# A change to a kernel

A Trainium2 kernel in raw Bass. Each change is traced through the code before it is run; then its result is given, and at the end why.

## The inputs

From the reference program:

~~~python
kernel_name = 'mk_early_fusion_d1_tok_img768_r4_b605f3'
~~~

The reference program's inputs, by name, type and shape:

~~~text
x: float32 [32, 3, 96, 96]
txt: float32 [32, 128, 192]
L0_tok_ln_gamma: float32 [3840]
L0_tok_ln_beta: float32 [3840]
L0_tok_W: float32 [192, 3840]
L0_tok_b: float32 [192]
L0_attn_w_key: float32 [512, 192]
L0_attn_w_value: float32 [512, 192]
L0_attn_w_query: float32 [512, 192]
L0_attn_w_gate: float32 [8, 192]
L0_attn_w_out: float32 [192, 512]
L0_ffn_norm_w: float32 [192]
L0_ffn_router_w: float32 [8, 192]
L0_ffn_gate_w: float32 [8, 384, 192]
L0_ffn_up_w: float32 [8, 384, 192]
L0_ffn_down_w: float32 [8, 192, 384]
~~~

## The kernel

This version passes the check below. Parts that the changes do not touch are left out, as marked.

~~~python
from contextlib import ExitStack
import concourse.bass as bass
from concourse import mybir
ALU = mybir.AluOpType
ACT = mybir.ActivationFunctionType
AX = mybir.AxisListType
F32 = mybir.dt.float32
F32R = mybir.dt.float32r
BF16 = mybir.dt.bfloat16
I32 = mybir.dt.int32
U32 = mybir.dt.uint32
P = 128
B = 32
D = 192
DH = 96
GRID = 6
NPATCH = GRID * GRID
CH = 3
PARTS = 5
PFEAT = 16 * 16 * PARTS * CH
SEQ = 164
TQ = 4
TILES = SEQ // TQ
PTILES = NPATCH // TQ
CHUNK = 16
CT_TILES = CHUNK // TQ
CHUNKS = -(-SEQ // CHUNK)
NH = 8
DK = 64
SPAD = CHUNKS * CHUNK
NE = 8
DE = 384
FC = DE // P
REGION = TILES * P + P
SLOTS = TILES * 2 + NE - 1
TAB = SLOTS + 2
D1 = P
D2 = D - P
LN_EPS = 1e-5
RMS_EPS = 1e-6
DECAY = 0.95
WRITE = 0.1
C_KEY, C_TOK = 0, CHUNKS
C_MASK = C_TOK + TILES
C_STAT = C_MASK + CHUNK
C_EXP = C_STAT + 24
C_SLOT = C_EXP + NE
C_DEST = C_SLOT + TAB
C_PAD = C_DEST + TILES
C_EPS = C_PAD + 2
C_ALL = C_EPS + 2
DROW = D + 3
TOKENS = B * SEQ
GROUP = 4
XC = D + NE
AC = XC + NE
UNITS = NE * FC // 2 + NE * 4
LN_GROUPS = ((9, 17), (17, 25), (25, 33), (33, 41), (0, 9))
XBUF = 3
class Steps:
    def __init__(self, eng, sem):
        self.eng, self.sem, self.base, self.n = eng, sem, 0, 0
    def mark(self, ins):
        self.n += 1
        return ins.then_inc(self.sem, 1)
    def wait(self):
        self.eng.wait_ge(self.sem, self.base + self.n)
    def wait_apart(self):
        self.wait()
        self.eng.nop(nofuse=True)
    def link(self, ins):
        self.mark(ins)
        self.wait()
def build(nc, x, txt, gamma, beta, W, bias, w_key, w_value, w_query, w_gate, w_out,
          norm_w, router_w, gate_w, up_w, down_w, consts, out):
    with ExitStack() as ctx:
# ... lines 77 to 79 left out
        def at(name, shape, dt, offset):
            return nc.alloc_sbuf_tensor_at(name, shape, dt, offset=offset)
        def room(nbytes):
            a = top[0]
            top[0] = a + nbytes + (-nbytes) % 32
            assert top[0] <= nc.sbuf_usable_end, top[0]
            return a
        def sb(name, shape, dt=F32):
            n = 4 if dt != BF16 else 2
            for s in shape[1:]:
                n *= s
            return at(name, shape, dt, room(n))
        def sem(name):
            return ctx.enter_context(nc.semaphore(name))
        r_w = room(NE * 3 * 2 * DE * 4 + NE * FC * 2 * D * 4)
        r_hres = room(TILES * D * 4)
        r_kv = room(2 * 2 * CHUNKS * P * 4)
        r_gh = room(2 * 2 * NH * D * 4)
        img = at("img", [P, CH, 64, 64], F32, r_w)
        imgT = at("imgT", [P, 8, 4, CH, P], F32, r_w + CH * 64 * 64 * 4)
        strip = [at(f"strip{i}", [P, CH, 4, P], F32, r_w + 98304 + 6144 * i) for i in range(2)]
        sqjunk = at("sqjunk", [P, CH, 32, 32], BF16, r_hres)
        wraw = at("wraw", [DH, 2, PFEAT], F32, r_w + 49152)
        gam = at("gam", [DH, PFEAT], F32, r_w + 49152 + 2 * PFEAT * 4)
        r_wd = r_w + NE * 3 * 2 * DE * 4
# ... lines 105 to 114 left out
        wk = at("wk", [P, 4, D], F32, r_kv)
        wq = at("wq", [P, 4, D], F32, r_kv + 3072)
        wv = at("wv", [P, 4, D], F32, r_kv + 6144)
        woraw = at("woraw", [DH, 2, NH * DK], F32, r_kv + 9216)
        woT = at("woT", [P, 4, D], F32, r_kv + 13312)
        wcT = at("wcT", [P, 24, 193], F32, r_kv)
        rw8 = at("rw8", [NE, D], F32, r_kv + 18560)
        nw8 = at("nw8", [NE, D], F32, r_kv + 19328)
        keysT = at("keysT", [DH, 2, CHUNKS, P], F32, r_kv)
        valsT = at("valsT", [DH, 2, CHUNKS, P], F32, r_kv + 2 * CHUNKS * P * 4)
        bet = at("bet", [DH, PFEAT], F32, r_hres)
        junk = at("junk", [DH, PFEAT], F32, r_hres + PFEAT * 4)
        hres = at("hres", [P, TILES * D], F32, r_hres)
        gT = at("gT", [DH, 2, NH, D], F32, r_gh)
        hT = at("hT", [DH, 2, NH, D], F32, r_gh + 2 * NH * D * 4)
# ... lines 130 to 162 left out
        colsum = sb("colsum", [DH, 2, 2])
        biasc = sb("biasc", [DH, 2])
        nwab = sb("nwab", [P, 2])
        wgT = sb("wgT", [DH, 2, NH])
        wqm = sb("wqm", [P, 4])
        rwm = sb("rwm", [NE, 1])
        rwsc = sb("rwsc", [DH, 2, NE])
        g8 = sb("g8", [NH, SPAD])
        kgate = sb("kgate", [P, CHUNKS])
# ... lines 172 to 193 left out
        vb = at("vb", [DH, 2, 2, P], F32, r_xT0)
# ... lines 195 to 205 left out
        disp = nc.dram_tensor("disp", [(NE + 1) * REGION, DROW], F32, kind="Internal").ap()
        ydram = nc.dram_tensor("ydram", [2 * TOKENS + 4 * P, D], F32, kind="Internal").ap()
        bank = [ctx.enter_context(nc.psum_tensor(f"bank{i}", [P, 512], F32)) for i in range(5)]
        pair = ctx.enter_context(nc.psum_tensor("pair", [P, 1024], F32))
        bank += [pair[:, 0:512], pair[:, 512:1024]]
        bank.append(ctx.enter_context(nc.psum_tensor("bank7", [P, 512], F32)))
        pair4 = pair[:].rearrange("p (k w) -> p k w", k=2)[:, :, 0:2 * AC].rearrange("p k (j w) -> p k j w", j=2)
        RK = 2 * AC
        s_attw, s_wraw, s_gam, s_bet, s_cst, s_par = (sem(n) for n in (
            "attn_weights_in", "patch_weights_in", "gamma_in", "beta_in", "consts_in", "params_in"))
        s_img, s_border, s_strip, s_txt, s_x0 = (sem(n) for n in ("image_in", "border_zero", "strip_ready", "text_in", "batch0_in"))
        s_rawg, s_rawd = sem("raw_gate_up_in"), sem("raw_down_in")
        s_pool = sem("pool_steps")
        s_dve, s_act = sem("dve_steps"), sem("act_steps")
        s_cons = sem("pool_constants")
        s_pg, s_eg = sem("product_mm"), sem("product_out")
        s_wprep, s_vb, s_row, s_rowout = sem("patch_weights_ready"), sem("row_lhs"), sem("row_mm"), sem("row_out")
        s_wt, s_wtout = sem("wT_mm"), sem("wT_out")
        s_it, s_itout = sem("imgT_mm"), sem("imgT_out")
        s_sq = sem("squares")
        s_pat, s_patout, s_pv, s_psd = sem("patch_mm"), sem("patch_read"), sem("patch_var"), sem("patch_std")
        s_ptok = sem("patch_tokens")
        s_v0, s_sd0, s_x0n, s_x0t, s_x0T = (sem(n) for n in ("var0", "std0", "x0_norm", "x0T_mm", "x0T_out"))
        s_wqc, s_rw8, s_h1, s_eps = sem("queries_centred"), sem("router_in"), sem("text_normed"), sem("std1_eps")
# ... lines 230 to 254 left out
        txt_q = txt.rearrange("b (n q) d -> q b n d", q=TQ)
        out_q = out.rearrange("b (n q) d -> q b n d", q=TQ)
        hres3 = hres.rearrange("p (n d) -> p n d", d=D)
        block = ctx.enter_context(nc.Block())
        def part_of(dr, s):
            return (1 if s == 0 else 3) if dr <= 0 else (4 if s == 0 else 2)
        wv5 = wraw[:].rearrange("p m (y x c) -> p m y x c", y=16, x=16)
        def pipeline(eng, step, parts, ahead, peel=0):
            first, last = -max(ahead), SLOTS - 1 - min(ahead)
            lo = -min(ahead) + (-min(ahead)) % 2 + peel
            n = (SLOTS - max(ahead) - lo) // 2
            def there(k):
                return "".join(p for p, a in zip(parts, ahead) if 0 <= k + a < SLOTS)
            for k in range(first, lo):
                step(k, k % 2, there(k))
            with eng.Fori(0, n) as i:
                for b in range(2):
                    step(2 * i + (lo + b), b)
            for k in range(lo + 2 * n, last + 1):
                step(k, k % 2, there(k))
        def nt(c):
            return min(CT_TILES, TILES - CT_TILES * c)
        def scattered(c):
            return 32 * (c // XBUF)
        def unit(n):
            k = n - NE * FC // 2
            return None if k < 0 else (k // 4, k // 2 % 2, k % 2)
        def load_results(eng, t):
            n = min(GROUP, TILES - t)
            eng.dma_start(yall[:, 2 * D * t:2 * D * (t + n)].rearrange("p (n w) -> p n w", n=n),
                          ydram[2 * P * t:2 * P * (t + n), :].rearrange("(n p k) d -> p n (k d)", p=P, k=2)
                          ).then_inc(s_yg[t // GROUP], 16)
        def store_results(eng, side):
            for t in range(0, TILES, GROUP):
                n = min(GROUP, TILES - t)
                eng.wait_ge(s_fin, t + n)
                for q in (2 * side, 2 * side + 1):
                    eng.dma_start(out_q[q][:, t:t + n, :], hres3[32 * q:32 * q + 32, t:t + n, :]).then_inc(s_out[side], 16)
        @block.sync
        def _(sp):
            sp.dma_start(wraw[:], W.rearrange("(m p) f -> p m f", p=DH)).then_inc(s_wraw, 16)
            sp.dma_start(bet[:], beta.partition_broadcast(DH)).then_inc(s_bet, 16)
            sp.dma_start(gam[:], gamma.partition_broadcast(DH)).then_inc(s_gam, 16)
            for c in range(CH):
                for ih in range(2):
                    for jh in range(2):
                        q = 32 * (2 * ih + jh)
                        r0, c0 = 8 - 8 * ih, 8 - 8 * jh
                        sp.dma_start(img[q:q + 32, c, r0:r0 + 56, c0:c0 + 56],
                                     x[:, c, 40 * ih:40 * ih + 56, 40 * jh:40 * jh + 56]).then_inc(s_img, 16)
            sp.wait_ge(s_wprep, 1)
            for q in range(TQ):
                sp.dma_start(hres3[32 * q:32 * q + 32, PTILES:TILES, :], txt_q[q]).then_inc(s_txt, 16)
            sp.wait_ge(s_it, 32)
            sp.wait_ge(s_sq, 18)
            sp.dma_start(x0[0][:], txt[0]).then_inc(s_x0, 16)
            sp.wait_ge(s_ptok, PTILES)
            for q in range(TQ):
                sp.dma_start(x0[1][PTILES * q:PTILES * q + PTILES, :],
                             hres3[32 * q:32 * q + 1, 0:PTILES, :]).then_inc(s_x0, 16)
            sp.wait_ge(s_pat, PTILES)
            sp.dma_start(raw_d1[:], down_w[:, 0:D1].rearrange("e p f -> p e f")).then_inc(s_rawd, 16)
            sp.dma_start(raw_d2[:], down_w[:, D1:D].rearrange("e p f -> p e f")).then_inc(s_rawd, 16)
# ... lines 318 to 333 left out
            def load_slot(s, b, first=False):
                if not first:
                    sp.wait_ge(s_xst, s - 1)
                    sp.wait_ge(s_dest, s - 1)
                row = sp.value_load(tab[0:1, 0, bass.ds(s, 1)], min_val=0, max_val=NE * REGION)
                sp.dma_start(xs[b][:, 0:D], disp[bass.ds(row, P), 0:D]).then_inc(s_xs[b], 16)
                sp.dma_start(xs[b][:, D:2 * P + 3], disp[bass.ds(row, P), D1:DROW]).then_inc(s_xs[b], 16)
# ... lines 341 to 354 left out
        @block.scalar
        def _(act):
            steps = Steps(act, s_act)
            act.dma_start(wk[:], w_key.rearrange("(c p) d -> p c d", p=P)).then_inc(s_attw, 16)
            act.dma_start(wq[:], w_query.rearrange("(c p) d -> p c d", p=P)).then_inc(s_attw, 16)
            act.dma_start(wv[:], w_value.rearrange("(c p) d -> p c d", p=P)).then_inc(s_attw, 16)
            act.dma_start(woraw[:], w_out.rearrange("(m p) f -> p m f", p=DH)).then_inc(s_attw, 16)
            act.dma_start(cst[:], consts).then_inc(s_cst, 16)
            act.dma_start(biasc[:], bias.rearrange("(m p) -> p m", p=DH)).then_inc(s_par, 16)
            act.dma_start(rw8[:], router_w).then_inc(s_rw8, 16)
            act.dma_start(nw8[:], norm_w.partition_broadcast(NE)).then_inc(s_rw8, 16)
            act.dma_start(nwab[:, 0:1], norm_w[0:D1].unsqueeze(1)).then_inc(s_par, 16)
            act.dma_start(nwab[0:D2, 1:2], norm_w[D1:D].unsqueeze(1)).then_inc(s_par, 16)
            for m in range(2):
                act.dma_start(wgT[:, m, :], w_gate[:, DH * m:DH * m + DH].rearrange("h p -> p h")).then_inc(s_par, 16)
            for k in range(2):
                act.wait_ge(s_pg, k + 1)
                nc.scalar.copy(woT[:, 2 * k:2 * k + 2, :], bank[k][:, 0:384]).then_inc(s_eg, 1)
            for n in range(2 * NH):
                act.wait_ge(s_pg, n + 3)
                dst = (gT if n % 2 == 0 else hT)[:, :, n // 2, :]
                nc.scalar.copy(dst, bank[n % 2][0:DH, 0:384].rearrange("p (m d) -> p m d", m=2)).then_inc(s_eg, 1)
            for g in range(12):
                act.wait_ge(s_wt, g + 1)
                nc.scalar.copy(wcT[:, 2 * g:2 * g + 2, 0:D],
                               bank[g % 2][:, 0:384].rearrange("p (k d) -> p k d", k=2)).then_inc(s_wtout, 1)
            act.wait_ge(s_border, 1)
            act.wait_ge(s_img, 16 * 12)
            act.wait_ge(s_wprep, 1)
            def squares(p):
                i, j = p // 3, p % 3
                nc.scalar.activation(sqjunk[:], img[:, :, 16 * i:16 * i + 32, 16 * j:16 * j + 32], ACT.Square,
                                     accum_out=sc[:, p:p + 1]).then_inc(s_sq, 1)
                act.wait_ge(s_sq, 2 * p + 1)
                nc.scalar.activation(sqjunk[:, :, 0:16, 0:16], img[:, :, 16 * i + 8:16 * i + 24, 16 * j + 8:16 * j + 24],
                                     ACT.Square, accum_out=sc[:, 9 + p:10 + p]).then_inc(s_sq, 1)
                act.wait_ge(s_sq, 2 * p + 2)
            for p in range(9):
                squares(p)
            def std_text(g):
                a, b = LN_GROUPS[g]
                act.wait_ge(s_v1, g + 1)
                nc.scalar.activation(std1[:, a:b], mvt[:, a:b, 1], ACT.Sqrt, bias=cst[:, C_EPS:C_EPS + 1]).then_inc(s_sd1, 1)
            def add_norm(g):
                act.wait_ge(s_r1, g + 1)
                for t in range(*LN_GROUPS[g]):
                    nc.scalar.activation(hres3[:, t, :], hres3[:, t, :], ACT.Identity, scale=a1[:, t:t + 1],
                                         bias=b1[:, t:t + 1]).then_inc(s_h1, 1)
# ... lines 403 to 423 left out
            def xT_out(c, half):
                act.wait_ge(s_t, 2 * c + half + 1)
                if c >= 2:
                    act.wait_ge(s_nu, c - 1)
                w = P * min(2, nt(c) - 2 * half)
                nc.scalar.copy(xT[c % 2][:, :, 256 * half:256 * half + w],
                               bank[1][0:DH, :].rearrange("p (m s) -> p m s", m=2)[:, :, 0:w]).then_inc(s_xT, 1)
# ... lines 431 to 437 left out
            def rows(c):
                act.wait_ge(s_rt, c + 1)
                if c >= 2:
                    act.wait_ge(s_nu, c - 1)
                nc.scalar.activation(crow[c % 2][:], bank[7][:, D:D + XC], ACT.Copy,
                                     scale=kgate[:, c:c + 1]).then_inc(s_rows, 1)
                nc.scalar.copy(arow[c % 2][:], bank[7][:, 0:D]).then_inc(s_rows, 1)
            def state_out(c):
                act.wait_ge(s_nu, c)
                nc.scalar.copy(nst[c % 2][:, :, 0:XC], bank[4][0:DH, 0:2 * XC].rearrange("p (m d) -> p m d", m=2)
                               ).then_inc(s_ns, 1)
            def std2(c):
                act.wait_ge(s_v2, c + 1)
                v = mv2[:, 0:nt(c), 1]
                nc.scalar.activation(sq[:, 0, 0:nt(c)], v, ACT.Sqrt, bias=cst[:, C_EPS:C_EPS + 1])
                nc.scalar.activation(sq[:, 1, 0:nt(c)], v, ACT.Sqrt, scale=1.0 + RMS_EPS,
                                     bias=cst[:, C_EPS + 1:C_EPS + 2]).then_inc(s_sd2, 1)
            def norm2(c):
                act.wait_ge(s_s2, c + 1)
                for j in range(nt(c)):
                    if c >= XBUF:
                        act.wait_ge(s_scat[c % XBUF][j], scattered(c))
                    nc.scalar.activation(xfd[c % XBUF][:, j, 0:D], hres3[:, 4 * c + j, :], ACT.Identity,
                                         scale=rs[:, c, 1, j:j + 1], bias=bb[:, c, 1, j:j + 1]).then_inc(s_xf, 1)
            def add_norm2(c):
                for j in range(nt(c)):
                    t = hres3[:, 4 * c + j, :]
                    nc.scalar.activation(t, t, ACT.Identity, scale=a2[:, c, j:j + 1],
                                         bias=bb[:, c, 0, j:j + 1]).then_inc(s_upd, 1)
# ... lines 467 to 523 left out
            store_results(act, 1)
        @block.gpsimd
        def _(pool):
            pool.memset(ident[:], 0.0).then_inc(s_pool, 1)
            pool.memset(onesb[:], 1.0).then_inc(s_pool, 1)
            pool.memset(ltri[:], 1.0).then_inc(s_pool, 1)
            pool.wait_ge(s_pool, 3)
            pool.affine_select(out=ident[:], in_=ident[:], compare_op=ALU.not_equal, fill=1.0, base=0,
                               pattern=[[-1, P]], channel_multiplier=1)
            pool.affine_select(out=ltri[:], in_=ltri[:], compare_op=ALU.is_gt, fill=0.0, base=0,
                               pattern=[[1, P]], channel_multiplier=-1).then_inc(s_cons, 1)
            pool.wait_ge(s_img, 16 * 12)
            pool.wait_ge(s_border, 1)
            for r in range(8):
                if r >= 2:
                    pool.wait_ge(s_it, 4 * (r - 1))
                for c in range(CH):
                    ins = pool.tensor_copy(strip[r % 2][:, c].rearrange("p m (y x) -> p m y x", y=8),
                                           img[:, c, 8 * r:8 * r + 8, :].rearrange("p y (m x) -> p m y x", m=4))
                ins.then_inc(s_strip, 1)
            def scatter(c):
                pool.wait_ge(s_pos, c + 1)
                for j in range(nt(c)):
                    pool.wait_ge(s_xf, 4 * c + j + 1)
                    pool.nop(nofuse=True)
                    for k in range(2):
                        pool.indirect_dma_start(disp, bass.IndirectOffsetOnAxis(
                            ap=posu[c % XBUF][:, 2 * j + k:2 * j + k + 1], axis=0), xfd[c % XBUF][:, j, :], None
                            ).then_inc(s_scat[c % XBUF][j], 16)
            for c in range(CHUNKS):
                scatter(c)
            def store(k, b):
                pool.wait_ge(s_y, k + 1)
                pool.tensor_copy(dnow[b][:], dest[:, bass.ds(k, 1)]).then_inc(s_dnow, 1)
                pool.wait_ge(s_dnow, k + 1)
                pool.nop(nofuse=True)
                pool.indirect_dma_start(ydram, bass.IndirectOffsetOnAxis(ap=dnow[b][:], axis=0),
                                        ysb[b][:], None).then_inc(s_ys[b], 16)
            with pool.Fori(0, SLOTS // 2) as i:
                for b in range(2):
                    store(2 * i + b, b)
            if SLOTS % 2:
                store(SLOTS - 1, 0)
        @block.tensor
        def _(pe):
            pe.wait_ge(s_cons, 1)
            pe.wait_ge(s_attw, 64)
            for k in range(4):
                for m in range(2):
                    ins = pe.transpose(bank[k // 2][:, 192 * (k % 2) + DH * m:192 * (k % 2) + DH * m + DH],
                                       woraw[:, m, P * k:P * k + P], ident[0:DH, 0:DH])
                if k % 2:
                    ins.then_inc(s_pg, 1)
            pe.wait_ge(s_wqc, 1)
            for n in range(2 * NH):
                h, o = n // 2, 64 * (n // 2 % 2)
                pe.wait_ge(s_eg, n + 1 if n else 2)
                lhs, rhs = (wk, wq) if n % 2 == 0 else (wv, woT)
                for m in range(2):
                    ins = pe.matmul(bank[n % 2][0:DH, D * m:D * m + D], lhs[o:o + 64, h // 2, DH * m:DH * m + DH],
                                    rhs[o:o + 64, h // 2, :], start=True, stop=True)
                ins.then_inc(s_pg, 1)
            pe.wait_ge(s_wprep, 1)
            for g in range(12):
                if g == 0:
                    pe.wait_ge(s_eg, 2 + 2 * NH)
                if g >= 2:
                    pe.wait_ge(s_wtout, g - 1)
                for kk in range(2):
# ... lines 593 to 606 left out
                                   ident[0:NE, 0:NE])
            ins.then_inc(s_row, 1)
            def img_t(g):
                if g >= 2:
                    pe.wait_ge(s_itout, g - 1)
                r, m = g // 4, g % 4
                pe.wait_ge(s_strip, r + 1)
                for c in range(CH):
                    ins = pe.transpose(bank[3 + g % 2][:, P * c:P * c + P], strip[r % 2][:, c, m, :], ident[:])
                ins.then_inc(s_it, 1)
            def patch(p):
                i, j = p // 3, p % 3
                pe.wait_ge(s_itout, min(32, 8 * i + 16))
                if p == 0:
                    pe.wait_ge(s_wtout, 12 + 1)
                if p >= 2:
                    pe.wait_ge(s_patout, p - 1)
                for k in range(24):
                    dr, s, c = k // 6, k // 3 % 2, k % 3
                    ins = pe.matmul(bank[5 + p % 2][:, 0:193], imgT[:, 2 * i + dr, j + s, c, :], wcT[:, k, :],
                                    start=(k == 0), stop=(k == 23))
                ins.then_inc(s_pat, 1)
# ... lines 629 to 677 left out
            def scores(c):
                w = P * nt(c)
                pe.wait_ge(s_xT, 2 * c + (nt(c) + 1) // 2)
                if c:
                    pe.wait_ge(s_sm, c)
                for m in range(2):
                    ins = pe.matmul(bank[0][:, 0:w], keysT[:, m, c, :], xT[c % 2][:, m, 0:w], start=(m == 0), stop=(m == 1))
                ins.then_inc(s_sc, 1)
            def past(c, j):
                o = bank[5 + j // 2][:, AC * (j % 2):AC * (j % 2) + AC]
                for m in range(2):
                    pe.matmul(o, xT[c % 2][:, m, P * j:P * j + P], nst[c % 2][:, m, :], start=(m == 0), stop=False)
            def present(c, j):
                o = bank[5 + j // 2][:, AC * (j % 2):AC * (j % 2) + XC]
                return pe.matmul(o, sm[:, P * j:P * j + P], crow[c % 2][:], start=False, stop=True)
            def ranks(c):
                pe.wait_ge(s_e, c + 1)
                o = bank[6][:, RK:RK + NE * nt(c)]
                pe.matmul(o, ltri[:], eb[:, :, 1:1 + nt(c)], start=True, stop=False)
                pe.matmul(o, onesb[:], ecs[:, :, 0:nt(c)], start=False, stop=True).then_inc(s_pf, 1)
            def state(c):
                pe.wait_ge(s_ns, c + 1)
                for m in range(2):
                    ins = pe.matmul(bank[4][0:DH, XC * m:XC * m + XC], arow[c % 2][:, DH * m:DH * m + DH], crow[c % 2][:],
                                    start=False, stop=True, skip_group_check=True)
                ins.then_inc(s_nu, 1)
# ... lines 704 to 826 left out
        @block.vector
        def _(v):
            st = Steps(v, s_dve)
            for ih in range(2):
                v.memset(img[64 * ih:64 * ih + 64, :, 56 * ih:56 * ih + 8, :], 0.0)
                for jh in range(2):
                    a, r0 = 64 * ih + 32 * jh, 8 - 8 * ih
                    ins = v.memset(img[a:a + 32, :, r0:r0 + 56, 56 * jh:56 * jh + 8], 0.0)
            ins.then_inc(s_border, 1)
            v.wait_ge(s_wraw, 16)
            v.wait_ge(s_bet, 16)
            for m in range(2):
                st.link(v.tensor_tensor_reduce(junk[:], wraw[:, m, :], bet[:], 1.0, 0.0, ALU.mult, ALU.add,
                                               colsum[:, 1, m:m + 1]))
            v.wait_ge(s_gam, 16)
            for m in range(2):
                if m:
                    v.wait_ge(s_attw, 64)
                    st.link(v.tensor_reduce(wqm[:], wq[:], AX.X, ALU.add))
                    st.link(v.tensor_scalar(wqm[:], wqm[:], 1.0 / D, None, ALU.mult))
                    v.tensor_tensor(wq[:], wq[:], wqm[:].unsqueeze(2).to_broadcast([P, 4, D]), ALU.subtract).then_inc(s_wqc, 1)
                st.link(v.tensor_tensor_reduce(wraw[:, m, :], wraw[:, m, :], gam[:], 1.0, 0.0, ALU.mult, ALU.add,
                                               colsum[:, 0, m:m + 1]))
            for m in range(2):
                for dr in range(2):
                    for s in range(2):
                        px, ox = (8, 0) if s == 0 else (0, 8)
                        y0 = 8 * ((dr + 1) % 2)
                        k = CH * part_of(dr, s)
                        dst = wv5[:, m, y0:y0 + 8, px:px + 8, k:k + CH]
                        st.mark(v.tensor_tensor(dst, dst, wv5[:, m, 8 * dr:8 * dr + 8, ox:ox + 8, 0:CH], ALU.add))
            v.wait_ge(s_par, 16 * 5)
            st.mark(v.tensor_tensor(colsum[:, 1, :], colsum[:, 1, :], biasc[:], ALU.add))
            st.wait()
            v.memset(vb[:], 1.0).then_inc(s_wprep, 1)
            v.wait_ge(s_wprep, 1)
            for k in range(2):
                for m in range(2):
                    st.mark(v.tensor_scalar(vb[:, k, m, :], vb[:, k, m, :], colsum[:, k, m:m + 1], None, ALU.mult))
            st.wait()
            v.wait_ge(s_rw8, 32)
            st.link(v.tensor_tensor(rw8[:], rw8[:], nw8[:], ALU.mult))
            st.link(v.tensor_reduce(rwm[:], rw8[:], AX.X, ALU.add))
# ... lines 870 to 877 left out
            for i in range(2):
                st.mark(v.memset(nst[i][:], 0.0))
            st.mark(v.memset(zrow[:], 0.0))
            v.memset(ecs[:], 0.0).then_inc(s_vb, 1)
            st.wait()
            v.wait_ge(s_row, 1)
            st.mark(v.tensor_copy(sumwb[:], bank[2][:, 0:D]))
# ... lines 885 to 888 left out
            v.tensor_copy(rwsc[:], router).then_inc(s_ns, 1)
            v.wait_ge(s_cst, 16)
            st.mark(v.tensor_copy(zrow[:, D + 1:DROW], cst[:, C_PAD:C_PAD + 2]))
            v.wait_ge(s_wt, 12)
            v.tensor_copy(wcT[:, :, D:D + 1], cst[:, C_STAT:C_STAT + 24].unsqueeze(2)).then_inc(s_wtout, 1)
            def img_out(g):
                v.wait_ge(s_it, g + 1)
                v.tensor_copy(imgT[:, g // 4, g % 4, :, :],
                              bank[3 + g % 2][:, 0:CH * P].rearrange("p (c t) -> p c t", c=CH)).then_inc(s_itout, 1)
            def patch_out(p):
                i, j = p // 3, p % 3
                acc = bank[5 + p % 2]
                mean, var, q, rs = (sd2[:, 25 + k:26 + k] for k in range(4))
                v.wait_ge(s_pat, p + 1)
                v.wait_ge(s_sq, 18)
                st.mark(v.tensor_scalar(mean, acc[:, D:D + 1], -1.0 / PFEAT, None, ALU.mult))
                st.link(v.tensor_tensor(var, sc[:, p:p + 1], sc[:, 9 + p:10 + p], ALU.add))
                st.link(v.tensor_tensor(q, mean, mean, ALU.mult))
                st.link(v.tensor_scalar(var, var, 1.0 / PFEAT, LN_EPS, ALU.mult, ALU.add))
                v.tensor_tensor(sd2[:, 16 + p:17 + p], var, q, ALU.subtract).then_inc(s_pv, 1)
                t = tmp[p % 2]
                v.scalar_tensor_tensor(out=t[:], in0=sumwb[:], scalar=mean, in1=acc[:, 0:D],
                                       op0=ALU.mult, op1=ALU.add).then_inc(s_patout, 1)
                v.wait_ge(s_patout, p + 1)
                v.wait_ge(s_psd, p + 1)
                st.link(v.reciprocal(rs, sd2[:, p:p + 1]))
                for q4 in range(4):
                    tt = GRID * (3 * (q4 // 2) + i) + 3 * (q4 % 2) + j
                    a, o = 32 * q4, 32 * (tt % TQ)
                    ins = v.scalar_tensor_tensor(out=hres3[o:o + 32, tt // TQ, :], in0=t[a:a + 32, :],
                                                 scalar=rs[a:a + 32, :], in1=constb[a:a + 32, :],
                                                 op0=ALU.mult, op1=ALU.add)
                ins.then_inc(s_ptok, 1)
            def stats1(g):
                a, b = LN_GROUPS[g]
                if g == 0:
                    v.wait_ge(s_txt, 64)
                if g == 4:
                    v.wait_ge(s_ptok, PTILES)
                for t in range(a, b):
                    st.mark(v.bn_stats(stats[:, t - a, :], hres3[:, t, :]))
                st.wait_apart()
                for t in range(a, b - 1):
                    st.mark(v.bn_aggr(mvt[:, t, :], stats[:, t - a, :]))
                v.bn_aggr(mvt[:, b - 1, :], stats[:, b - 1 - a, :]).then_inc(s_v1, 1)
# ... lines 934 to 941 left out
                                       op0=ALU.mult, op1=ALU.mult).then_inc(s_r1, 1)
                st.link(v.reciprocal(den1[:, a:b], den1[:, a:b]))
                st.mark(v.tensor_tensor(aD[:, a:b], den1[:, a:b], cst[:, C_TOK + a:C_TOK + b], ALU.mult))
            for g in range(16):
                img_out(g)
            for i in range(3):
                for j in range(3):
# ... lines 949 to 991 left out
            def mask(c):
                w = P * nt(c)
                v.wait_ge(s_sc, c + 1)
                v.tensor_tensor(sm[:, 0:w].rearrange("p (t b) -> p t b", b=B),
                                bank[0][:, 0:w].rearrange("p (t b) -> p t b", b=B),
                                cst[:, C_MASK:C_MASK + TQ * nt(c)].unsqueeze(2).to_broadcast([P, TQ * nt(c), B]),
                                ALU.mult).then_inc(s_sm, 1)
            def residual(c):
                for j in range(nt(c)):
                    n = 4 * c + j
                    if j % 2 == 0:
                        v.wait_ge(s_o, 2 * c + j // 2 + 1)
                    v.scalar_tensor_tensor(out=hres3[:, n, :], in0=pair4[:, j // 2, j % 2, 0:D], scalar=aD[:, n:n + 1],
                                           in1=hres3[:, n, :], op0=ALU.mult, op1=ALU.add).then_inc(s_h2, 1)
            def sums(c):
                a, b = -(-nt(c) // 2), min(2, nt(c))
                zz = z[:, 0:nt(c), :].rearrange("p (k j) e -> p k j e", k=a)
                st.link(v.tensor_tensor(zz, pair4[:, 0:a, 0:b, D:XC],
                                        aD[:, 4 * c:4 * c + nt(c)].rearrange("p (k j) -> p k j", k=a).unsqueeze(3)
                                        .to_broadcast([P, a, b, NE]), ALU.mult))
                v.tensor_tensor(zz, pair4[:, 0:a, 0:b, XC:AC], zz, ALU.add).then_inc(s_z, 1)
            def stats_2(c):
                v.wait_ge(s_h2, 4 * c + nt(c))
                for j in range(nt(c)):
                    st.mark(v.bn_stats(stats2[:, j, :], hres3[:, 4 * c + j, :]))
                st.wait_apart()
                for j in range(nt(c)):
                    ins = v.bn_aggr(mv2[:, j, :], stats2[:, j, :])
                ins.then_inc(s_v2, 1)
# ... lines 1021 to 1063 left out
            def scale2(c):
                n = nt(c)
                v.wait_ge(s_sd2, c + 1)
                st.link(v.reciprocal(rs[:, c, :, 0:n], sq[:, :, 0:n]))
                st.mark(v.tensor_scalar(a2[:, c, 0:n], rs[:, c, 0, 0:n], 1.0, None, ALU.add))
                v.scalar_tensor_tensor(out=bb[:, c, :, 0:n], in0=mv2[:, 0:n, 0].unsqueeze(1).to_broadcast([P, 2, n]),
                                       scalar=-1.0, in1=rs[:, c, :, 0:n], op0=ALU.mult, op1=ALU.mult).then_inc(s_s2, 1)
                v.wait_ge(s_s2, c + 1)
# ... lines 1072 to 1179 left out
_INS = ['x', 'txt', 'L0_tok_ln_gamma', 'L0_tok_ln_beta', 'L0_tok_W', 'L0_tok_b', 'L0_attn_w_key', 'L0_attn_w_value',
# ... lines 1181 to 1194 left out
        dr, s = k // 6 - 1, k // 3 % 2
# ... lines 1196 to 1205 left out
def kernel(**inputs):
# ... lines 1207 to 1211 left out
    for name in _INS:
        a = np.ascontiguousarray(inputs[name])
        arrays[f"in_{name}"] = a
        args.append(nc.dram_tensor(f"in_{name}", a.shape, mybir.dt.from_np(a.dtype), kind="ExternalInput").ap())
    arrays["in_consts"] = shape_constants()
    args.append(nc.dram_tensor("in_consts", (P, C_ALL), F32, kind="ExternalInput").ap())
    args.append(nc.dram_tensor("out_0", (B, SEQ, D), F32, kind="ExternalOutput").ap())
# ... lines 1219 to 1222 left out
~~~

## The check

Each version is built for the chip and then run in the instruction-level simulator with its race detector on. The run must end, and the outputs must be finite and agree with the reference within bounds. A version can fail by a data race, a semaphore race, a deadlock, NaN or inf, wrong values, a read of memory that it has not written, or a refusal by the build. The simulator fills memory that was never written with NaN and refuses most reads of bytes that still belong to an earlier tile.

## Change 1, to the kernel above

~~~diff
--- before.py
+++ after.py
@@ -55,7 +55,7 @@
 XC = D + NE
 AC = XC + NE
 UNITS = NE * FC // 2 + NE * 4
-LN_GROUPS = ((9, 17), (17, 25), (25, 33), (33, 41), (0, 9))
+LN_GROUPS = ((17, 25), (25, 33), (33, 41), (9, 17), (0, 9))
 XBUF = 3
 class Steps:
     def __init__(self, eng, sem):
@@ -98,7 +98,7 @@
         img = at("img", [P, CH, 64, 64], F32, r_w)
         imgT = at("imgT", [P, 8, 4, CH, P], F32, r_w + CH * 64 * 64 * 4)
         strip = [at(f"strip{i}", [P, CH, 4, P], F32, r_w + 98304 + 6144 * i) for i in range(2)]
-        sqjunk = at("sqjunk", [P, CH, 32, 32], BF16, r_hres)
+        sqjunk = at("sqjunk", [P, CH, 32, 32], BF16, r_hres + PTILES * D * 4)
         wraw = at("wraw", [DH, 2, PFEAT], F32, r_w + 49152)
         gam = at("gam", [DH, PFEAT], F32, r_w + 49152 + 2 * PFEAT * 4)
         r_wd = r_w + NE * 3 * 2 * DE * 4
@@ -122,8 +122,9 @@
         nw8 = at("nw8", [NE, D], F32, r_kv + 19328)
         keysT = at("keysT", [DH, 2, CHUNKS, P], F32, r_kv)
         valsT = at("valsT", [DH, 2, CHUNKS, P], F32, r_kv + 2 * CHUNKS * P * 4)
-        bet = at("bet", [DH, PFEAT], F32, r_hres)
-        junk = at("junk", [DH, PFEAT], F32, r_hres + PFEAT * 4)
+        bet = at("bet", [DH, PFEAT], F32, r_w + 49152 + 3 * PFEAT * 4)
+        wsc = at("wsc", [DH, 2, PFEAT], F32, r_hres)
+        gb1 = at("gb1", [1, 2 * PFEAT], F32, r_hres)
         hres = at("hres", [P, TILES * D], F32, r_hres)
         gT = at("gT", [DH, 2, NH, D], F32, r_gh)
         hT = at("hT", [DH, 2, NH, D], F32, r_gh + 2 * NH * D * 4)
@@ -165,6 +166,7 @@
         nwab = sb("nwab", [P, 2])
         wgT = sb("wgT", [DH, 2, NH])
         wqm = sb("wqm", [P, 4])
+        onesf = sb("onesf", [1, DH])
         rwm = sb("rwm", [NE, 1])
         rwsc = sb("rwsc", [DH, 2, NE])
         g8 = sb("g8", [NH, SPAD])
@@ -211,17 +213,19 @@
         bank.append(ctx.enter_context(nc.psum_tensor("bank7", [P, 512], F32)))
         pair4 = pair[:].rearrange("p (k w) -> p k w", k=2)[:, :, 0:2 * AC].rearrange("p k (j w) -> p k j w", j=2)
         RK = 2 * AC
-        s_attw, s_wraw, s_gam, s_bet, s_cst, s_par = (sem(n) for n in (
-            "attn_weights_in", "patch_weights_in", "gamma_in", "beta_in", "consts_in", "params_in"))
-        s_img, s_border, s_strip, s_txt, s_x0 = (sem(n) for n in ("image_in", "border_zero", "strip_ready", "text_in", "batch0_in"))
+        s_attw, s_gb, s_cst, s_par = (sem(n) for n in ("attn_weights_in", "gamma_beta_in", "consts_in", "params_in"))
+        s_wraw = [sem(f"patch_weights_in{m}") for m in range(2)]
+        s_gbm, s_gbo, s_wsc = sem("gamma_beta_mm"), sem("gamma_beta_out"), sem("patch_weights_scaled")
+        s_img, s_border, s_strip, s_x0 = (sem(n) for n in ("image_in", "border_zero", "strip_ready", "batch0_in"))
+        s_txt = [sem(f"text_in{i}") for i in range(2)]
         s_rawg, s_rawd = sem("raw_gate_up_in"), sem("raw_down_in")
         s_pool = sem("pool_steps")
         s_dve, s_act = sem("dve_steps"), sem("act_steps")
         s_cons = sem("pool_constants")
-        s_pg, s_eg = sem("product_mm"), sem("product_out")
+        s_pg, s_ega, s_egd = sem("product_mm"), sem("product_out_act"), sem("product_out_dve")
         s_wprep, s_vb, s_row, s_rowout = sem("patch_weights_ready"), sem("row_lhs"), sem("row_mm"), sem("row_out")
         s_wt, s_wtout = sem("wT_mm"), sem("wT_out")
-        s_it, s_itout = sem("imgT_mm"), sem("imgT_out")
+        s_it, s_itd, s_ita, s_strip1 = sem("imgT_mm"), sem("imgT_out_dve"), sem("imgT_out_act"), sem("strip_ready_dve")
         s_sq = sem("squares")
         s_pat, s_patout, s_pv, s_psd = sem("patch_mm"), sem("patch_read"), sem("patch_var"), sem("patch_std")
         s_ptok = sem("patch_tokens")
@@ -258,7 +262,7 @@
         block = ctx.enter_context(nc.Block())
         def part_of(dr, s):
             return (1 if s == 0 else 3) if dr <= 0 else (4 if s == 0 else 2)
-        wv5 = wraw[:].rearrange("p m (y x c) -> p m y x c", y=16, x=16)
+        wv5 = wsc[:].rearrange("p m (y x c) -> p m y x c", y=16, x=16)
         def pipeline(eng, step, parts, ahead, peel=0):
             first, last = -max(ahead), SLOTS - 1 - min(ahead)
             lo = -min(ahead) + (-min(ahead)) % 2 + peel
@@ -292,9 +296,14 @@
                     eng.dma_start(out_q[q][:, t:t + n, :], hres3[32 * q:32 * q + 32, t:t + n, :]).then_inc(s_out[side], 16)
         @block.sync
         def _(sp):
-            sp.dma_start(wraw[:], W.rearrange("(m p) f -> p m f", p=DH)).then_inc(s_wraw, 16)
-            sp.dma_start(bet[:], beta.partition_broadcast(DH)).then_inc(s_bet, 16)
-            sp.dma_start(gam[:], gamma.partition_broadcast(DH)).then_inc(s_gam, 16)
+            for k, w in enumerate((gamma, beta)):
+                sp.dma_start(gb1[:, PFEAT * k:PFEAT * k + PFEAT], w.unsqueeze(0)).then_inc(s_gb, 16)
+            sp.dma_start(wq[:], w_query.rearrange("(c p) d -> p c d", p=P)).then_inc(s_attw, 16)
+            sp.dma_start(woraw[:], w_out.rearrange("(m p) f -> p m f", p=DH)).then_inc(s_attw, 16)
+            sp.dma_start(wk[:], w_key.rearrange("(c p) d -> p c d", p=P)).then_inc(s_attw, 16)
+            sp.dma_start(wv[:], w_value.rearrange("(c p) d -> p c d", p=P)).then_inc(s_attw, 16)
+            for m in range(2):
+                sp.dma_start(wraw[:, m, :], W[DH * m:DH * m + DH, :]).then_inc(s_wraw[m], 16)
             for c in range(CH):
                 for ih in range(2):
                     for jh in range(2):
@@ -302,9 +311,12 @@
                         r0, c0 = 8 - 8 * ih, 8 - 8 * jh
                         sp.dma_start(img[q:q + 32, c, r0:r0 + 56, c0:c0 + 56],
                                      x[:, c, 40 * ih:40 * ih + 56, 40 * jh:40 * jh + 56]).then_inc(s_img, 16)
-            sp.wait_ge(s_wprep, 1)
+            sp.wait_ge(s_wt, 12)
             for q in range(TQ):
-                sp.dma_start(hres3[32 * q:32 * q + 32, PTILES:TILES, :], txt_q[q]).then_inc(s_txt, 16)
+                sp.dma_start(hres3[32 * q:32 * q + 32, PTILES + 8:TILES, :], txt_q[q][:, 8:]).then_inc(s_txt[0], 16)
+            sp.wait_ge(s_sq, 18)
+            for q in range(TQ):
+                sp.dma_start(hres3[32 * q:32 * q + 32, PTILES:PTILES + 8, :], txt_q[q][:, 0:8]).then_inc(s_txt[1], 16)
             sp.wait_ge(s_it, 32)
             sp.wait_ge(s_sq, 18)
             sp.dma_start(x0[0][:], txt[0]).then_inc(s_x0, 16)
@@ -355,10 +367,6 @@
         @block.scalar
         def _(act):
             steps = Steps(act, s_act)
-            act.dma_start(wk[:], w_key.rearrange("(c p) d -> p c d", p=P)).then_inc(s_attw, 16)
-            act.dma_start(wq[:], w_query.rearrange("(c p) d -> p c d", p=P)).then_inc(s_attw, 16)
-            act.dma_start(wv[:], w_value.rearrange("(c p) d -> p c d", p=P)).then_inc(s_attw, 16)
-            act.dma_start(woraw[:], w_out.rearrange("(m p) f -> p m f", p=DH)).then_inc(s_attw, 16)
             act.dma_start(cst[:], consts).then_inc(s_cst, 16)
             act.dma_start(biasc[:], bias.rearrange("(m p) -> p m", p=DH)).then_inc(s_par, 16)
             act.dma_start(rw8[:], router_w).then_inc(s_rw8, 16)
@@ -367,20 +375,31 @@
             act.dma_start(nwab[0:D2, 1:2], norm_w[D1:D].unsqueeze(1)).then_inc(s_par, 16)
             for m in range(2):
                 act.dma_start(wgT[:, m, :], w_gate[:, DH * m:DH * m + DH].rearrange("h p -> p h")).then_inc(s_par, 16)
+            def spread(n):
+                act.wait_ge(s_gbm, n + 1)
+                to = (gam, bet)[n // 8]
+                nc.scalar.copy(to[:, 480 * (n % 8):480 * (n % 8) + 480], bank[4 + n % 4][0:DH, 0:480]).then_inc(s_gbo, 1)
+            for n in range(8):
+                spread(n)
             for k in range(2):
                 act.wait_ge(s_pg, k + 1)
-                nc.scalar.copy(woT[:, 2 * k:2 * k + 2, :], bank[k][:, 0:384]).then_inc(s_eg, 1)
-            for n in range(2 * NH):
+                nc.scalar.copy(woT[:, 2 * k:2 * k + 2, :], bank[k][:, 0:384]).then_inc(s_ega, 1)
+            for n in range(0, 2 * NH, 2):
                 act.wait_ge(s_pg, n + 3)
-                dst = (gT if n % 2 == 0 else hT)[:, :, n // 2, :]
-                nc.scalar.copy(dst, bank[n % 2][0:DH, 0:384].rearrange("p (m d) -> p m d", m=2)).then_inc(s_eg, 1)
+                nc.scalar.copy(gT[:, :, n // 2, :], bank[n % 4][0:DH, 0:384].rearrange("p (m d) -> p m d", m=2)
+                               ).then_inc(s_ega, 1)
+            for n in range(8, 16):
+                spread(n)
             for g in range(12):
                 act.wait_ge(s_wt, g + 1)
                 nc.scalar.copy(wcT[:, 2 * g:2 * g + 2, 0:D],
                                bank[g % 2][:, 0:384].rearrange("p (k d) -> p k d", k=2)).then_inc(s_wtout, 1)
             act.wait_ge(s_border, 1)
             act.wait_ge(s_img, 16 * 12)
-            act.wait_ge(s_wprep, 1)
+            for g in range(1, 16, 2):
+                act.wait_ge(s_it, g + 1)
+                nc.scalar.copy(imgT[:, g // 4, g % 4, :, :], bank[3 + g % 2][:, 0:CH * P].rearrange("p (c t) -> p c t", c=CH)
+                               ).then_inc(s_ita, 1)
             def squares(p):
                 i, j = p // 3, p % 3
                 nc.scalar.activation(sqjunk[:], img[:, :, 16 * i:16 * i + 32, 16 * j:16 * j + 32], ACT.Square,
@@ -524,17 +543,29 @@
             store_results(act, 1)
         @block.gpsimd
         def _(pool):
+            pool.memset(onesf[:], 1.0).then_inc(s_pool, 1)
             pool.memset(ident[:], 0.0).then_inc(s_pool, 1)
             pool.memset(onesb[:], 1.0).then_inc(s_pool, 1)
             pool.memset(ltri[:], 1.0).then_inc(s_pool, 1)
-            pool.wait_ge(s_pool, 3)
+            pool.wait_ge(s_pool, 4)
             pool.affine_select(out=ident[:], in_=ident[:], compare_op=ALU.not_equal, fill=1.0, base=0,
                                pattern=[[-1, P]], channel_multiplier=1)
             pool.affine_select(out=ltri[:], in_=ltri[:], compare_op=ALU.is_gt, fill=0.0, base=0,
                                pattern=[[1, P]], channel_multiplier=-1).then_inc(s_cons, 1)
+            for ih in range(2):
+                pool.wait_ge(s_pool, 4 + 3 * ih)
+                pool.memset(img[64 * ih:64 * ih + 64, :, 56 * ih:56 * ih + 8, :], 0.0).then_inc(s_pool, 1)
+                for jh in range(2):
+                    a, r0 = 64 * ih + 32 * jh, 8 - 8 * ih
+                    pool.wait_ge(s_pool, 5 + 3 * ih + jh)
+                    ins = pool.memset(img[a:a + 32, :, r0:r0 + 56, 56 * jh:56 * jh + 8], 0.0)
+                    if not (ih and jh):
+                        ins.then_inc(s_pool, 1)
+            ins.then_inc(s_border, 1)
+            pool.wait_ge(s_wprep, 1)
             pool.wait_ge(s_img, 16 * 12)
             pool.wait_ge(s_border, 1)
-            for r in range(8):
+            for r in (0, 2, 4, 5, 6, 7):
                 if r >= 2:
                     pool.wait_ge(s_it, 4 * (r - 1))
                 for c in range(CH):
@@ -566,6 +597,15 @@
                 store(SLOTS - 1, 0)
         @block.tensor
         def _(pe):
+            def spread(n):
+                if n >= 4:
+                    pe.wait_ge(s_gbo, n - 3)
+                pe.matmul(bank[4 + n % 4][0:DH, 0:480], onesf[:], gb1[:, 480 * n:480 * n + 480], start=True, stop=True
+                          ).then_inc(s_gbm, 1)
+            pe.wait_ge(s_pool, 1)
+            pe.wait_ge(s_gb, 32)
+            for n in range(8):
+                spread(n)
             pe.wait_ge(s_cons, 1)
             pe.wait_ge(s_attw, 64)
             for k in range(4):
@@ -577,16 +617,21 @@
             pe.wait_ge(s_wqc, 1)
             for n in range(2 * NH):
                 h, o = n // 2, 64 * (n // 2 % 2)
-                pe.wait_ge(s_eg, n + 1 if n else 2)
+                pe.wait_ge(s_ega, 2)
+                if n >= 4:
+                    pe.wait_ge(*((s_egd, (n - 3) // 2) if n % 2 else (s_ega, n // 2 + 1)))
                 lhs, rhs = (wk, wq) if n % 2 == 0 else (wv, woT)
                 for m in range(2):
-                    ins = pe.matmul(bank[n % 2][0:DH, D * m:D * m + D], lhs[o:o + 64, h // 2, DH * m:DH * m + DH],
+                    ins = pe.matmul(bank[n % 4][0:DH, D * m:D * m + D], lhs[o:o + 64, h // 2, DH * m:DH * m + DH],
                                     rhs[o:o + 64, h // 2, :], start=True, stop=True)
                 ins.then_inc(s_pg, 1)
-            pe.wait_ge(s_wprep, 1)
+            for n in range(8, 16):
+                spread(n)
+            pe.wait_ge(s_wsc, 8)
             for g in range(12):
                 if g == 0:
-                    pe.wait_ge(s_eg, 2 + 2 * NH)
+                    pe.wait_ge(s_ega, 2 + NH)
+                    pe.wait_ge(s_egd, NH)
                 if g >= 2:
                     pe.wait_ge(s_wtout, g - 1)
                 for kk in range(2):
@@ -607,16 +652,22 @@
                                    ident[0:NE, 0:NE])
             ins.then_inc(s_row, 1)
             def img_t(g):
-                if g >= 2:
-                    pe.wait_ge(s_itout, g - 1)
+                if 2 <= g < 18:
+                    pe.wait_ge((s_itd, s_ita)[g % 2], g // 2)
+                elif g >= 18:
+                    pe.wait_ge(s_itd, g - 9)
                 r, m = g // 4, g % 4
-                pe.wait_ge(s_strip, r + 1)
+                if r in (1, 3):
+                    pe.wait_ge(s_strip1, r // 2 + 1)
+                else:
+                    pe.wait_ge(s_strip, r // 2 + 1 if r < 4 else r - 1)
                 for c in range(CH):
                     ins = pe.transpose(bank[3 + g % 2][:, P * c:P * c + P], strip[r % 2][:, c, m, :], ident[:])
                 ins.then_inc(s_it, 1)
             def patch(p):
                 i, j = p // 3, p % 3
-                pe.wait_ge(s_itout, min(32, 8 * i + 16))
+                pe.wait_ge(s_itd, 8 * i + 8)
+                pe.wait_ge(s_ita, 8)
                 if p == 0:
                     pe.wait_ge(s_wtout, 12 + 1)
                 if p >= 2:
@@ -827,43 +878,6 @@
         @block.vector
         def _(v):
             st = Steps(v, s_dve)
-            for ih in range(2):
-                v.memset(img[64 * ih:64 * ih + 64, :, 56 * ih:56 * ih + 8, :], 0.0)
-                for jh in range(2):
-                    a, r0 = 64 * ih + 32 * jh, 8 - 8 * ih
-                    ins = v.memset(img[a:a + 32, :, r0:r0 + 56, 56 * jh:56 * jh + 8], 0.0)
-            ins.then_inc(s_border, 1)
-            v.wait_ge(s_wraw, 16)
-            v.wait_ge(s_bet, 16)
-            for m in range(2):
-                st.link(v.tensor_tensor_reduce(junk[:], wraw[:, m, :], bet[:], 1.0, 0.0, ALU.mult, ALU.add,
-                                               colsum[:, 1, m:m + 1]))
-            v.wait_ge(s_gam, 16)
-            for m in range(2):
-                if m:
-                    v.wait_ge(s_attw, 64)
-                    st.link(v.tensor_reduce(wqm[:], wq[:], AX.X, ALU.add))
-                    st.link(v.tensor_scalar(wqm[:], wqm[:], 1.0 / D, None, ALU.mult))
-                    v.tensor_tensor(wq[:], wq[:], wqm[:].unsqueeze(2).to_broadcast([P, 4, D]), ALU.subtract).then_inc(s_wqc, 1)
-                st.link(v.tensor_tensor_reduce(wraw[:, m, :], wraw[:, m, :], gam[:], 1.0, 0.0, ALU.mult, ALU.add,
-                                               colsum[:, 0, m:m + 1]))
-            for m in range(2):
-                for dr in range(2):
-                    for s in range(2):
-                        px, ox = (8, 0) if s == 0 else (0, 8)
-                        y0 = 8 * ((dr + 1) % 2)
-                        k = CH * part_of(dr, s)
-                        dst = wv5[:, m, y0:y0 + 8, px:px + 8, k:k + CH]
-                        st.mark(v.tensor_tensor(dst, dst, wv5[:, m, 8 * dr:8 * dr + 8, ox:ox + 8, 0:CH], ALU.add))
-            v.wait_ge(s_par, 16 * 5)
-            st.mark(v.tensor_tensor(colsum[:, 1, :], colsum[:, 1, :], biasc[:], ALU.add))
-            st.wait()
-            v.memset(vb[:], 1.0).then_inc(s_wprep, 1)
-            v.wait_ge(s_wprep, 1)
-            for k in range(2):
-                for m in range(2):
-                    st.mark(v.tensor_scalar(vb[:, k, m, :], vb[:, k, m, :], colsum[:, k, m:m + 1], None, ALU.mult))
-            st.wait()
             v.wait_ge(s_rw8, 32)
             st.link(v.tensor_tensor(rw8[:], rw8[:], nw8[:], ALU.mult))
             st.link(v.tensor_reduce(rwm[:], rw8[:], AX.X, ALU.add))
@@ -878,6 +892,39 @@
             for i in range(2):
                 st.mark(v.memset(nst[i][:], 0.0))
             st.mark(v.memset(zrow[:], 0.0))
+            v.wait_ge(s_attw, 64)
+            st.link(v.tensor_reduce(wqm[:], wq[:], AX.X, ALU.add))
+            st.link(v.tensor_scalar(wqm[:], wqm[:], 1.0 / D, None, ALU.mult))
+            v.tensor_tensor(wq[:], wq[:], wqm[:].unsqueeze(2).to_broadcast([P, 4, D]), ALU.subtract).then_inc(s_wqc, 1)
+            for n in range(1, 2 * NH, 2):
+                v.wait_ge(s_pg, n + 3)
+                v.tensor_copy(hT[:, :, n // 2, :], bank[n % 4][0:DH, 0:384].rearrange("p (m d) -> p m d", m=2)
+                              ).then_inc(s_egd, 1)
+            v.wait_ge(s_gbo, 16)
+            for m in range(2):
+                v.wait_ge(s_wraw[m], 16)
+                st.link(v.tensor_tensor_reduce(wsc[:, m, :], wraw[:, m, :], gam[:], 1.0, 0.0, ALU.mult, ALU.add,
+                                               colsum[:, 0, m:m + 1]))
+            for m in range(2):
+                for dr in range(2):
+                    for s in range(2):
+                        px, ox = (8, 0) if s == 0 else (0, 8)
+                        y0 = 8 * ((dr + 1) % 2)
+                        k = CH * part_of(dr, s)
+                        dst = wv5[:, m, y0:y0 + 8, px:px + 8, k:k + CH]
+                        v.tensor_tensor(dst, dst, wv5[:, m, 8 * dr:8 * dr + 8, ox:ox + 8, 0:CH], ALU.add).then_inc(s_wsc, 1)
+            for m in range(2):
+                st.link(v.tensor_tensor_reduce(wraw[:, m, :], wraw[:, m, :], bet[:], 1.0, 0.0, ALU.mult, ALU.add,
+                                               colsum[:, 1, m:m + 1]))
+            v.wait_ge(s_par, 16 * 5)
+            st.mark(v.tensor_tensor(colsum[:, 1, :], colsum[:, 1, :], biasc[:], ALU.add))
+            st.wait()
+            v.memset(vb[:], 1.0).then_inc(s_wprep, 1)
+            v.wait_ge(s_wprep, 1)
+            for k in range(2):
+                for m in range(2):
+                    st.mark(v.tensor_scalar(vb[:, k, m, :], vb[:, k, m, :], colsum[:, k, m:m + 1], None, ALU.mult))
+            st.wait()
             v.memset(ecs[:], 0.0).then_inc(s_vb, 1)
             st.wait()
             v.wait_ge(s_row, 1)
@@ -894,13 +941,13 @@
             def img_out(g):
                 v.wait_ge(s_it, g + 1)
                 v.tensor_copy(imgT[:, g // 4, g % 4, :, :],
-                              bank[3 + g % 2][:, 0:CH * P].rearrange("p (c t) -> p c t", c=CH)).then_inc(s_itout, 1)
+                              bank[3 + g % 2][:, 0:CH * P].rearrange("p (c t) -> p c t", c=CH)).then_inc(s_itd, 1)
             def patch_out(p):
                 i, j = p // 3, p % 3
                 acc = bank[5 + p % 2]
                 mean, var, q, rs = (sd2[:, 25 + k:26 + k] for k in range(4))
                 v.wait_ge(s_pat, p + 1)
-                v.wait_ge(s_sq, 18)
+                v.wait_ge(s_sq, 2 * p + 2)
                 st.mark(v.tensor_scalar(mean, acc[:, D:D + 1], -1.0 / PFEAT, None, ALU.mult))
                 st.link(v.tensor_tensor(var, sc[:, p:p + 1], sc[:, 9 + p:10 + p], ALU.add))
                 st.link(v.tensor_tensor(q, mean, mean, ALU.mult))
@@ -922,7 +969,9 @@
             def stats1(g):
                 a, b = LN_GROUPS[g]
                 if g == 0:
-                    v.wait_ge(s_txt, 64)
+                    v.wait_ge(s_txt[0], 64)
+                if g == 3:
+                    v.wait_ge(s_txt[1], 64)
                 if g == 4:
                     v.wait_ge(s_ptok, PTILES)
                 for t in range(a, b):
@@ -942,7 +991,19 @@
                                        op0=ALU.mult, op1=ALU.mult).then_inc(s_r1, 1)
                 st.link(v.reciprocal(den1[:, a:b], den1[:, a:b]))
                 st.mark(v.tensor_tensor(aD[:, a:b], den1[:, a:b], cst[:, C_TOK + a:C_TOK + b], ALU.mult))
-            for g in range(16):
+            v.wait_ge(s_img, 16 * 12)
+            v.wait_ge(s_border, 1)
+            def strip_out(r):
+                if r >= 2:
+                    v.wait_ge(s_it, 4 * (r - 1))
+                for c in range(CH):
+                    ins = v.tensor_copy(strip[r % 2][:, c].rearrange("p m (y x) -> p m y x", y=8),
+                                        img[:, c, 8 * r:8 * r + 8, :].rearrange("p y (m x) -> p m y x", m=4))
+                ins.then_inc(s_strip1, 1)
+            strip_out(1)
+            for g in range(0, 16, 2):
+                if g == 8:
+                    strip_out(3)
                 img_out(g)
             for i in range(3):
                 for j in range(3):
~~~

### Trace

1. Hunks, in order.
 - `LN_GROUPS` is reordered.
 - `sqjunk` moves to `r_hres + PTILES * D * 4`.
 - `bet` moves into `r_w`; `wsc` and `gb1` are new at `r_hres`; `onesf` is new, with `junk` gone.
 - Semaphores: `s_wraw` and `s_txt` become lists; `s_gb`, `s_gbm`, `s_gbo`, `s_wsc`, `s_ega/egd`, `s_itd/ita`, `s_strip1` are new.
 - `wv5` views `wsc`.
 - Sync: gamma and beta go to one row, attention loads move here, text is split.
 - Scalar: `spread`, only the even products, odd `imgT` copies.
 - Pool: border memsets, six strips.
 - PE: `spread`, four product banks, new waits.
 - Vector: prologue moved and rewritten, odd products, strips 1 and 3, new text waits.

2. Bytes in `r_w`. PFEAT = 3840, so a row is 15360 bytes. `img` holds 0..49152, `wraw` 49152..79872, `gam` 79872..95232, `bet` 95232..110592. The region is 73728 + 36864 = 110592, so `bet` ends exactly at its end. `imgT` covers 49152..98304 and the strips 98304..110592, so all three weight buffers lie under them. Can a strip or `imgT` write beat the last `bet` read? Pool has `pool.wait_ge(s_wprep, 1)` before its strips, and `s_wprep` follows the `st.link` of both beta reductions. Vector's strips come later in its own program. Scalar's `imgT` copy waits `s_it`, which needs strip 0 and so `s_wprep`. Those waits order every overwrite.

3. Bytes in `r_hres` (31488). `gb1` and `wsc` both cover 0..30720; `sqjunk` covers 6912..13056, exactly tiles 9..16. `wsc` over `gb1`: vector waits `s_gbo` 16, which means the sixteen matmuls reading `gb1` finished. `sqjunk` over `wsc`: scalar runs `act.wait_ge(s_wt, g + 1)` up to 12 before `squares`. Text for tiles 17..40 (from byte 13056) waits `s_wt` 12; tiles 9..16 wait `s_sq` 18. Patch tokens use 0..6912, clear of `sqjunk`, and vector waited `s_wt` 12 before them. This is why `patch_out` can drop to `s_sq, 2 * p + 2`: it reads `sc` columns p and 9+p, written by increments 2p+1 and 2p+2.

4. Broadcast by matmul. `onesf` is [1,96], the slice [1,480], the output [96,480] in fp32: 1920 bytes, within one bank. 16 × 480 = 7680 covers both rows, and `(gam, bet)[n // 8]` matches their order. PE n=4 waits `s_gbo` 1, n=8 waits 5, n=15 waits 12: always the copy of n-4, the same bank. Scalar waits `s_gbm` n+1. Are the operands written first? `gb1` by `s_gb` 32, the full sum of two DMAs. `onesf` by `s_pool` 1.

5. Could `s_pool` 1 be met by the `ident` memset instead? Each Q7 core is FIFO, as the Trainium skill's page on TensorE states, and per its GPSIMD reference an instruction completes when all eight cores are done. So the second memset cannot finish on all cores before the first, and count 1 belongs to `onesf`. The border memsets count 4→5→6→7→8→9, with waits 4,5,6,7,8,9 matching `4 + 3*ih` and `5 + 3*ih + jh`; the sixth raises `s_border`. Their areas are disjoint from the image DMAs: for ih=0, jh=0 the data occupies rows and columns 8..63 and the zeros 0..7.

6. Products. Transposes give `s_pg` 2, product n gives n+3. PE n=0..3 waits `s_ega` 2, then uses banks 0..3. n=4 waits `s_ega` 3, the copy of n=0; n=5 waits `s_egd` 1, the copy of n=1; n=14 waits `s_ega` 8, the copy of n=10; n=15 waits `s_egd` 6, the copy of n=11. Totals are `s_ega` 10 and `s_egd` 8, equal to the waits before g=0 of the weight transposes. For the product copies scalar reads banks 0 and 2, vector 1 and 3, so these two engines share no bank there.

7. Can the engines lock up? PE issues spread 0..7, products, spread 8..15, then waits `s_wsc` 8. Scalar copies in the same order. Vector centres `wq` after `s_attw` 64 (four DMAs), copies odd products, then waits `s_gbo` 16. Spread 12 needs `s_gbo` 9, which scalar gives after product 14. No cycle appears. Sync's added waits depend on PE and scalar only.

8. Weight values. `wsc` gets W·gamma; the eight in-place adds read channels 0:3 and write channels of parts 1..4, so none overlaps, and they give `s_wsc` 8. The beta reduction then reads the raw `wraw`, untouched so far, and overwrites it. The PE transposes lie in omitted lines; `wv5` is their natural source and now names `wsc`. Whether anything there names `wraw` is unseen.

9. Moved vector block. The rw8 work, `nst` and `zrow` memsets now precede the old `s_par` and `s_wprep` points. Lines between are left out, as are the addresses of `nst` and `zrow`; nothing printed shows them needing those waits. `s_vb` is still raised after `st.wait()` on the four `vb` products, so PE's row inputs are complete.

10. Strips. Pool order 0,2,4,5,6,7 gives `s_strip` 1..6; PE waits r=0:1, r=2:2, r=4:3, r=7:6, and `s_strip1` 1 and 2 for r=1,3. Reuse: Pool r=2 waits `s_it` 4, vector r=3 waits 8, Pool r=5 waits 16, after r=3 was transposed. `strip_out(3)` sits before `img_out(8)`: PE must reach g=7, which needs `s_itd` 3 at g=6 (copies 0,2,4) and `s_ita` 3 at g=7 (1,3,5). All are available, so it does not stall.

11. `imgT` copies. PE g=2 waits `s_itd` 1, g=3 `s_ita` 1, g=16 `s_itd` 8, g=17 `s_ita` 8, g=18 `s_itd` 9 (copy of g=16), g=31 `s_itd` 22 (the copy of g=29, since 8 + 14 = 22). Patch row i needs `s_itd` 8i+8 and `s_ita` 8: sums 16, 24, 32, as before. Scalar reads bank 4 while vector reads bank 3. Bank 4 was last used by a spread, whose copy precedes `s_wsc`, on which PE waited.

12. Groups. Text tiles 17..40 come in groups 0..2 under `s_txt[0]`, 9..16 in group 3 under `s_txt[1]`, each at 64 for four DMAs. Does the reorder break `s_h1` counts? Tiles 0..8 stay last, so a chunk from 0 on still needs 36, 40, 41; a reader of tile 12 alone by its count would differ, but that would sit in omitted lines. `den1`, `a1` and `mvt` are indexed by tile.

13. Weighing. No printed line yields a fault. Residual risk lies in omitted readers of `s_h1`, in what the early memsets alias, and in the transposes' source. The riskiest new access is `sqjunk` and text over `wsc`, closed by `act.wait_ge(s_wt, g + 1)` and `sp.wait_ge(s_wt, 12)`. The forecast is that the version passes.

Verdict before the run: it passes the check (chance of passing: 84 in 100).

### Result

The version passed the check. It also gave the right result on a Trainium2 chip.

## Why change 1 passed

A near version failed with a data race:

~~~text
RaceCondition: Serialization hazard (Pool instruction with Q7 core 2 writing SBUF partitions 32-47 then Pool instruction with Q7 core 0 writing SBUF partitions 32-47): the earlier instruction is Pool instruction #12 and engine Pool is only synchronized with Pool instructions through #8 when the current instruction issues; two Q7 cores both reading, or both writing, the same 16 SBUF partitions at the same time can corrupt data and hang the Pool engine (seen on trn2 hardware). Make the Pool engine wait for the earlier instruction's completion before it issues the current one.
Earlier instruction:
[cut]
~~~

From that version to this one:

~~~diff
--- before.py
+++ after.py
@@ -554,8 +554,12 @@
                                pattern=[[1, P]], channel_multiplier=-1).then_inc(s_cons, 1)
             for ih in range(2):
-                pool.memset(img[64 * ih:64 * ih + 64, :, 56 * ih:56 * ih + 8, :], 0.0)
+                pool.wait_ge(s_pool, 4 + 3 * ih)
+                pool.memset(img[64 * ih:64 * ih + 64, :, 56 * ih:56 * ih + 8, :], 0.0).then_inc(s_pool, 1)
                 for jh in range(2):
                     a, r0 = 64 * ih + 32 * jh, 8 - 8 * ih
+                    pool.wait_ge(s_pool, 5 + 3 * ih + jh)
                     ins = pool.memset(img[a:a + 32, :, r0:r0 + 56, 56 * jh:56 * jh + 8], 0.0)
+                    if not (ih and jh):
+                        ins.then_inc(s_pool, 1)
             ins.then_inc(s_border, 1)
             pool.wait_ge(s_wprep, 1)
~~~

The weakest place is the border clearing, which moved from the Vector engine to Pool. The first memset, `img[64 * ih:64 * ih + 64, ...]`, starts at partition 0 for `ih` 0, so Q7 core 2 writes partitions 32-47. The `jh` 1 memset starts at partition 32, so core 0 writes the same 16 partitions. The near version issued them with no wait between, and its message names exactly this pair of cores and partitions.

The bytes differ (rows 0..7 against rows 8..63), so the hazard is two cores on one 16-partition block, not overlapping data. That rule comes from the message; the GPSIMD reference adds that consecutive Pool instructions are no barrier between cores. The message says the pair can corrupt data and hang Pool on trn2.

Here the six memsets are chained. The first waits 4 and raises `s_pool` to 5; the `jh` 0 one waits 5 and gives 6; the `jh` 1 one waits 6 through `pool.wait_ge(s_pool, 5 + 3 * ih + jh)`. The `ih` 1 memsets wait 7, 8 and 9, and the last raises `s_border`. In the version before, these memsets ran as `v.memset`, where no Q7 cores take part.

The trace in hindsight. The counts in step 5 decided it: waits 5 to 9 place each border memset but the first after the one before; wait 4 on the first only repeats the earlier `pool.wait_ge(s_pool, 4)`. The step treated them as bookkeeping beside byte areas "disjoint from the image DMAs" and did not ask why they exist: the core map shifts with the operand's start partition. Step 13 accordingly ranked `sqjunk` as riskiest, not the border memsets.

Steps 8, 9 and 12 rested partly on omitted lines: the source of the weight transposes, the addresses of `nst` and `zrow`, and the readers of `s_h1`. The simulator pass and the correct chip result settle these doubts for this version.

To carry over. When memsets or copies move to Pool, map the Q7 cores from each operand's start partition, and check that a completion wait separates neighbouring instructions where different cores touch the same 16 partitions, even if their bytes are disjoint.
